# A change to a kernel

A Trainium2 kernel in raw Bass. Each change is traced through the code before it is run; then its result is given, and at the end why.

## The inputs

From the reference program:

~~~python
kernel_name = 'mk_gnn_preln_d2_gnn_r32_8e1ee1'
~~~

The reference program's inputs, by name, type and shape:

~~~text
x: float32 [256, 512]
src: int32 [4096]
dst: int32 [4096]
edge_attr_20: float32 [4096, 20]
edge_attr_4: float32 [4096, 4]
edge_weight: float32 [4096]
L0_gnn_weight: float32 [512, 512]
L0_gnn_bias: float32 [512]
L1_gnn_w_in2f_s: float32 [128, 32]
L1_gnn_w_in2f_v: float32 [128, 32]
L1_gnn_W1: float32 [20, 32]
L1_gnn_b1: float32 [32]
L1_gnn_W2: float32 [32, 192]
L1_gnn_b2: float32 [192]
L1_gnn_w_f2o1_s: float32 [64, 128]
L1_gnn_w_f2o1_v: float32 [64, 128]
L1_gnn_w_f2o2_s: float32 [128, 128]
L1_gnn_w_f2o2_v: float32 [128, 128]
~~~

## The kernel

This version passes the check below. Parts that the changes do not touch are left out, as marked.

~~~python
from contextlib import ExitStack
import math
import concourse.bass as bass
from concourse import mybir
P = 128
F32 = mybir.dt.float32
F32R = mybir.dt.float32r
BF16 = mybir.dt.bfloat16
I32 = mybir.dt.int32
ALU = mybir.AluOpType
ACT = mybir.ActivationFunctionType
NODES = 256
FEAT = 512
EDGES = 4096
B = FEAT // 4
F = 32
RADIAL = 20
NCH = NODES // P
KCH = FEAT // P
GROUPS = 4
CHUNKS = EDGES // (GROUPS * P)
TILES = GROUPS * CHUNKS
GLEN = EDGES // GROUPS
LN_EPS = 1e-5
H_SCALE = 1.0 / math.sqrt(B) / math.sqrt(2 * F)
IS3 = 1.0 / math.sqrt(3.0)
OUT_SCALE = 1.0 / math.sqrt(B)
WARM_UP = 17
LO_DVE = [2, 2, 2, 2, 1, 1, 1, 1]
W_IN_S, W_IN_V, W_O1VT, W_O2V, W_O2S, W_O1S = 0, 32, 64, 192, 320, 448
W_PACK = 576
FIL_ORDER = (0, 3, 2, 1)
def gnn_kernel(nc, x, idx, dst_row, edge_cols, radial, w1_diag, w2_diag, b2_rows, w_pack, gcn_w, gcn_b, out):
    with ExitStack() as ctx:
        def sb(name, shape, dt=F32):
            return ctx.enter_context(nc.sbuf_tensor(name, shape, dt))
        def sem(name):
            return ctx.enter_context(nc.semaphore(name))
        bank = [ctx.enter_context(nc.psum_tensor(f"bank{i}", [P, 512], F32)) for i in range(8)]
# ... lines 40 to 53 left out
        os2_ps = bank[5][:, 0:NODES]
# ... lines 55 to 66 left out
        wp = sb("wp", [P, W_PACK])
# ... lines 68 to 71 left out
        S = sb("S", [P, TILES, NODES], BF16)
        D = sb("D", [P, TILES, NODES], BF16)
        S_r = sb("S_r", [P, TILES, NODES], F32R)
        DT = sb("DT", [P, NCH, EDGES], BF16)
# ... lines 76 to 83 left out
        degs = sb("degs", [P, 2 * NCH])
        roots = sb("roots", [P, 2 * NCH])
# ... lines 86 to 99 left out
        z_abs = sb("z_abs", [P, GLEN])
        radial_sb = z_abs[0:GROUPS * RADIAL]
        z_pos = sb("z_pos", [P, GLEN])
        hid = sb("hid", [P, GLEN])
        hid_hi = sb("hid_hi", [P, GLEN], F32R)
        hid_lo = sb("hid_lo", [P, GLEN], F32R)
        h1t = hid[:].rearrange("p (c f) -> p c f", c=NCH)
        w2_sb = sb("w2_sb", [P, GROUPS * 4 * F])
        w2_hi = sb("w2_hi", [P, GROUPS * 4 * F], F32R)
        w2_lo = sb("w2_lo", [P, GROUPS * 4 * F], F32R)
        b2_hi = sb("b2_hi", [2, 4 * F], F32R)
        b2_parts = sb("b2_parts", [2, 4 * F], F32R)
        q = sb("q", [P, TILES, 4])
        QW = sb("QW", [P, TILES, 6, F])
        fil_sb = sb("fil_sb", [P, 2, GROUPS, 3, F])
        early = QW[:].rearrange("p t c f -> p (t c f)")
        gw = early[:, 0:2048].rearrange("p (k n) -> p k n", k=KCH)
        dst_b = early[:, 2048:4096].bitcast(BF16)
        free = D[:].rearrange("p t n -> p (t n)").bitcast(F32)
        M = free[:, 0:2048].rearrange("p (b t m f) -> p b t m f", b=2, t=GROUPS, m=8)
        dot3 = free[:, 2048:2432].rearrange("p (t c f) -> p t c f", t=GROUPS, c=3)
        dot2 = free[:, 2432:2560].rearrange("p (t f) -> p t f", t=GROUPS)
        out_sb = free[:, 2560:3584].rearrange("p (c f) -> p c f", c=NCH)
        M_hi, M_lo = (part[:].rearrange("p k n -> p (k n)").rearrange("p (b t m f) -> p b t m f", b=2, t=GROUPS, m=8)
                      for part in (gw_hi, gw_lo))
        wvv = sb("wvv", [P, 3, P])
        o2s = sb("o2s", [P, P])
        agg_sb = sb("agg_sb", [P, 2, NODES])
        t_abs, t_exp, t_ln, t_pos = (z_pos[:, i * NODES:(i + 1) * NODES] for i in range(4))
        os1 = sb("os1", [P, NODES])
        half = sb("half", [P, 1])
        warm = sb("warm", [P, NODES], BF16)
        half_ready, warm_ready = map(sem, ("half_ready", "warm_ready"))
        in_idx, in_x, in_edge, in_radial, in_w1 = map(sem, ("in_idx", "in_x", "in_edge", "in_radial", "in_w1"))
        in_gw, in_gw2, in_pack, in_w2, in_b2, in_bias, in_dst = map(sem, ("in_gw", "in_gw2", "in_pack", "in_w2", "in_b2", "in_bias", "in_dst"))
        out_done = sem("out_done")
# ... lines 136 to 139 left out
        count_ready, adjsum_done, adj_ready, degs_ready = map(sem, ("count_ready", "adjsum_done", "adj_ready", "degs_ready"))
        roots_ready, rsq_ready, yhi_ready, ylo_ready, conv_done = map(sem, ("roots_ready", "rsq_ready", "yhi_ready", "ylo_ready", "conv_done"))
# ... lines 142 to 148 left out
        hid_ready, hid_hi_ready, hid_lo_ready, w2_hi_ready, w2_lo_ready = map(sem, ("hid_ready", "hid_hi_ready", "hid_lo_ready", "w2_hi_ready", "w2_lo_ready"))
        b2_hi_ready, b2_ready, sign_f_ready, sign_ready = map(sem, ("b2_hi_ready", "b2_ready", "sign_f_ready", "sign_ready"))
        filsb_ready, filter1_ready, o1s_ready = map(sem, ("filsb_ready", "filter1_ready", "o1s_ready"))
        q_ready, fil_done, qw_ready = map(sem, ("q_ready", "fil_done", "qw_ready"))
        gath_done, gath_used, dot_step, m_ready, mhi_ready, mlo_ready, mlo_pool_ready, scat_hi_done, scat_lo_done = map(
            sem, ("gath_done", "gath_used", "dot_step", "m_ready", "mhi_ready", "mlo_ready", "mlo_pool_ready", "scat_hi_done", "scat_lo_done"))
        wvv_zeroed, wvv_done, wvv_ready, o2s_ready, agg_done, os1_done = map(sem, ("wvv_zeroed", "wvv_done", "wvv_ready", "o2s_ready", "agg_done", "os1_done"))
        agg_ready = [sem(f"agg{i}_ready") for i in range(2)]
        t_abs_ready, t_exp_ready, t_ln_ready, t_pos_ready, os1_ready, fin_done, os2_done, out_ready = map(
            sem, ("t_abs_ready", "t_exp_ready", "t_ln_ready", "t_pos_ready", "os1_ready", "fin_done", "os2_done", "out_ready"))
        x_v = x.rearrange("(c p) f -> p c f", p=P)
        out_v = out.rearrange("(c p) f -> p c f", p=P)
        gw_v = gcn_w.rearrange("(k p) n -> p k n", p=P)
        block = ctx.enter_context(nc.Block())
        @block.sync
        def _(sp):
            sp.dma_start(idx_i[:], idx).then_inc(in_idx, 16)
            sp.dma_start(w1_sb[:], w1_diag).then_inc(in_w1, 16)
            sp.dma_start(radial_sb, radial).then_inc(in_radial, 16)
            sp.dma_start(x_sb[:], x_v).then_inc(in_x, 16)
            sp.dma_start(edge_sb[:], edge_cols).then_inc(in_edge, 16)
            sp.dma_start(b2_sb[:], b2_rows).then_inc(in_b2, 16)
            sp.dma_start(w2_sb[:], w2_diag).then_inc(in_w2, 16)
            sp.dma_start(gw[:, 0:2], gw_v[:, 0:2]).then_inc(in_gw, 16)
            sp.dma_start(gw[:, 2:4], gw_v[:, 2:4]).then_inc(in_gw2, 16)
            sp.dma_start(bias_sb[:], gcn_b.to_broadcast([P, FEAT])).then_inc(in_bias, 16)
            sp.dma_start(wp[:], w_pack).then_inc(in_pack, 16)
            for c in range(NCH):
                sp.wait_ge(out_ready, c + 1)
                sp.dma_start(out_v[:, c, B:FEAT], out_sb[:, c, B:FEAT]).then_inc(out_done, 16)
            sp.wait_ge(out_ready, NCH + 1)
            sp.dma_start(out_v[:, :, 0:B], out_sb[:, :, 0:B]).then_inc(out_done, 16)
            sp.wait_ge(out_done, 16 * (NCH + 1))
        @block.gpsimd
        def _(pool):
            nc.gpsimd.iota(iota_b[:], [[1, NODES]], base=0, channel_multiplier=0,
                           allow_small_or_imprecise_dtypes=True).then_inc(iota_ready, 1)
            nc.gpsimd.memset(ident_wide[:], 0.0).then_inc(ident0, 1)
            pool.wait_ge(ident0, 1)
            nc.gpsimd.affine_select(out=ident_wide[:], in_=ident_wide[:], compare_op=ALU.not_equal, fill=1.0,
                                    base=P, pattern=[[-1, 3 * P]], channel_multiplier=1).then_inc(ident_ready, 1)
            nc.gpsimd.iota(node_id[:], [[P, NCH]], base=0, channel_multiplier=1,
                           allow_small_or_imprecise_dtypes=True).then_inc(iota_ready, 1)
            pool.wait_ge(ident_ready, 1)
            nc.gpsimd.tensor_copy(ident_b[:], ident).then_inc(identb_ready, 1)
            nc.gpsimd.iota(sign_f[:], [[0, P]], base=-1, channel_multiplier=2,
                           allow_small_or_imprecise_dtypes=True).then_inc(sign_f_ready, 1)
            pool.wait_ge(sign_f_ready, 1)
            nc.gpsimd.tensor_copy(sign[:], sign_f[:]).then_inc(sign_ready, 1)
            nc.gpsimd.memset(wvv[:], 0.0).then_inc(wvv_zeroed, 1)
            pool.wait_ge(in_edge, 16)
            nc.gpsimd.tensor_tensor(q[:], edge_sb[:, 0:4 * TILES].rearrange("p (t c) -> p t c", c=4),
                                    edge_sb[:, 4 * TILES:5 * TILES, None].to_broadcast([P, TILES, 4]),
                                    ALU.mult).then_inc(q_ready, 1)
            nc.gpsimd.dma_start(dst_b, dst_row.to_broadcast([P, EDGES])).then_inc(in_dst, 16)
            pool.wait_ge(in_b2, 16)
            pool.wait_ge(b2_hi_ready, 1)
            nc.gpsimd.tensor_tensor(b2_parts[:], b2_sb[:, 1], b2_hi[:].bitcast(F32), ALU.subtract).then_inc(b2_ready, 1)
            pool.wait_ge(w2_hi_ready, 1)
            nc.gpsimd.tensor_tensor(w2_lo[:], w2_sb[:], w2_hi[:].bitcast(F32), ALU.subtract).then_inc(w2_lo_ready, 1)
            for n, ready in enumerate((in_gw, in_gw2)):
                pool.wait_ge(gw_hi_ready, n + 1)
                nc.gpsimd.tensor_tensor(gw_lo[:, 2 * n:2 * n + 2], gw[:, 2 * n:2 * n + 2],
                                        gw_hi[:, 2 * n:2 * n + 2].bitcast(F32), ALU.subtract).then_inc(gw_lo_ready, 1)
            def hidden(n):
                cols = slice(512 * n, 512 * n + 512)
                pool.wait_ge(z_ln_ready, n + 1)
                nc.gpsimd.tensor_tensor(hid[:, cols], z_abs[:, cols], z_pos[:, cols], ALU.add).then_inc(hid_ready, 1)
                pool.wait_ge(hid_hi_ready, n + 1)
                nc.gpsimd.tensor_tensor(hid_lo[:, cols], hid[:, cols], hid_hi[:, cols].bitcast(F32),
                                        ALU.subtract).then_inc(hid_lo_ready, 1)
            hidden(0)
            pool.wait_ge(in_bias, 16)
            pool.wait_ge(in_x, 16)
            pool.wait_ge(stats_done, NCH)
            pool.wait_ge(h0_ready, NCH)
            nc.gpsimd.tensor_tensor(x_sb[:], x_sb[:], bias_sb[:, None, :].to_broadcast([P, NCH, FEAT]),
                                    ALU.add).then_inc(xb_ready, 1)
            hidden(1)
            pool.wait_ge(q_ready, 1)
            pool.wait_ge(gw_lo_ready, 2)
            def filters(k):
                ts = slice(k * GROUPS, (k + 1) * GROUPS)
                pool.wait_ge(filsb_ready, k + 1)
                if k == 2:
                    pool.wait_ge(dt_ready, 2 * NCH)
                nc.gpsimd.tensor_tensor(QW[:, ts, 0:5:4], fil_sb[:, k % 2, :, 0:2],
                                        q[:, ts, 0:1, None].to_broadcast([P, GROUPS, 2, F]),
                                        ALU.mult).then_inc(qw_ready, 1)
                nc.gpsimd.tensor_tensor(QW[:, ts, 1:4], fil_sb[:, k % 2, :, 2:3].to_broadcast([P, GROUPS, 3, F]),
                                        q[:, ts, 1:4, None].to_broadcast([P, GROUPS, 3, F]),
                                        ALU.mult).then_inc(qw_ready, 1)
            for k in range(4):
                filters(k)
            for k in range(CHUNKS):
                pool.wait_ge(mhi_ready, k + 1)
                if k >= 2:
                    pool.wait_ge(scat_lo_done, k - 1)
                gs = slice(LO_DVE[k], GROUPS)
                nc.gpsimd.tensor_tensor(M_lo[:, k % 2, gs], M[:, k % 2, gs], M_hi[:, k % 2, gs].bitcast(F32),
                                        ALU.subtract).then_inc(mlo_pool_ready, 1)
                if k + 4 < CHUNKS:
                    filters(k + 4)
            pool.wait_ge(in_pack, 16)
            nc.gpsimd.tensor_scalar(o2s[:], wp[:, W_O2S:W_O2S + P], OUT_SCALE, None, ALU.mult).then_inc(o2s_ready, 1)
            pool.wait_ge(o2s_ready, 1)
            nc.gpsimd.tensor_scalar(wp[F:2 * F, W_O1S:W_O1S + P], wp[F:2 * F, W_O1S:W_O1S + P], IS3, None,
                                    ALU.mult).then_inc(o1s_ready, 1)
        @block.scalar
        def _(act):
            nc.scalar.preload_act_table_set("natural_log_exp_and_others")
            act.wait_ge(in_edge, 16)
            act.wait_ge(half_ready, 1)
            b1 = edge_sb[:, 5 * TILES:5 * TILES + 1]
            def softplus_from_psum(n):
                cols = slice(512 * n, 512 * n + 512)
                act.wait_ge(z_done, n + 1)
                nc.scalar.activation(z_abs[:, cols], z_ps[n], ACT.Abs, bias=b1).then_inc(z_abs_ready, 1)
                nc.scalar.activation(z_pos[:, cols], z_ps[n], ACT.Relu, bias=b1).then_inc(z_free, 1)
            act.wait_ge(in_b2, 16)
            nc.scalar.copy(b2_hi[:], b2_sb[:, 0]).then_inc(b2_hi_ready, 1)
# ... lines 270 to 282 left out
            for n in range(2):
                cols = slice(512 * n, 512 * n + 512)
                act.wait_ge(z_abs_ready, n + 1)
                nc.scalar.activation(z_abs[:, cols], z_abs[:, cols], ACT.Exp, scale=-1.0).then_inc(z_exp_ready, 1)
            for n in range(2):
                cols = slice(512 * n, 512 * n + 512)
                act.wait_ge(z_exp_ready, n + 1)
                nc.scalar.activation(z_abs[:, cols], z_abs[:, cols], ACT.Ln, bias=half[:], scale=0.5).then_inc(z_ln_ready, 1)
            nc.scalar.preload_act_table_set("sqrt_and_others")
            def scatter_onehots(k):
                act.wait_ge(onehots_ready, k + 1)
                nc.scalar.copy(S_r[:, k * GROUPS:(k + 1) * GROUPS], S[:, k * GROUPS:(k + 1) * GROUPS]).then_inc(sr_ready, 1)
            act.wait_ge(degs_ready, 2)
            nc.scalar.activation(roots[:], degs[:], ACT.Sqrt).then_inc(roots_ready, 1)
            def high_of_hidden(n):
                cols = slice(512 * n, 512 * n + 512)
                act.wait_ge(hid_ready, n + 1)
                nc.scalar.copy(hid_hi[:, cols], hid[:, cols]).then_inc(hid_hi_ready, 1)
            high_of_hidden(0)
            def filters_out(k):
                fil = fil_ps[k % 2].rearrange("p (t h f) -> p t h f", t=GROUPS, h=4)
                act.wait_ge(fil_done, k + 1)
                if k == 0:
                    act.wait_ge(gw_lo_ready, 2)
                if k == 2:
                    act.wait_ge(dt_ready, 2 * NCH)
                if k >= 2:
                    act.wait_ge(qw_ready, 2 * k - 2)
                nc.scalar.copy(fil_sb[:, k % 2], fil[:, :, 0:3]).then_inc(filsb_ready, 1)
                nc.scalar.copy(QW[:, k * GROUPS:(k + 1) * GROUPS, 5], fil[:, :, 3]).then_inc(filter1_ready, 1)
            for k in range(4):
                scatter_onehots(k)
            high_of_hidden(1)
            filters_out(0)
            act.wait_ge(negmean1_ready, 1)
            nc.scalar.activation(h1[:, 0], x1[:, 0], ACT.Relu, bias=negmean1[:, 0:1]).then_inc(h1_ready[0], 1)
            filters_out(1)
            act.wait_ge(h1t_done, 1)
            act.wait_ge(hid_lo_ready, 2)
            nc.scalar.copy(h1t[:, 0], h1t_ps[0]).then_inc(h1t_ready[0], 1)
            for c in range(NCH):
                act.wait_ge(negmean1_ready, c + 1)
                nc.scalar.activation(squares[:, c], x1[:, c], ACT.Square, bias=negmean1[:, c:c + 1],
                                     accum_out=sumsq1[:, c:c + 1]).then_inc(sumsq1_ready, 1)
            act.wait_ge(sumsq1_ready, 2)
            act.wait_ge(eps_ready, 1)
            nc.scalar.activation(std1[:], sumsq1[:], ACT.Sqrt, bias=eps_col[:],
                                 scale=1.0 / (FEAT * H_SCALE ** 2)).then_inc(std1_ready, 1)
            for k in range(2, 4):
                filters_out(k)
            nc.scalar.preload_act_table_set("natural_log_exp_and_others")
            for k in range(CHUNKS):
                act.wait_ge(m_ready, k + 1)
                if k >= 2:
                    act.wait_ge(scat_hi_done, k - 1)
                nc.scalar.copy(M_hi[:, k % 2], M[:, k % 2]).then_inc(mhi_ready, 1)
                if k + 4 < CHUNKS:
                    filters_out(k + 4)
                    scatter_onehots(k + 4)
            act.wait_ge(wvv_zeroed, 1)
            act.wait_ge(wvv_done, 1)
            nc.scalar.mul(wvv[2 * F:P, 0:3:2], wvv_ps[2 * F:P, None, :].to_broadcast([2 * F, 2, P]),
                          OUT_SCALE).then_inc(wvv_ready, 1)
            nc.scalar.mul(wvv[0:2 * F, 1], wvv_ps[0:2 * F], OUT_SCALE).then_inc(wvv_ready, 1)
            act.wait_ge(agg_done, 1)
            nc.scalar.copy(agg_sb[:, 0], agg_ps[0]).then_inc(agg_ready[0], 1)
            act.wait_ge(os1_done, 1)
            nc.scalar.activation(t_abs, os1_ps, ACT.Abs).then_inc(t_abs_ready, 1)
            act.wait_ge(t_abs_ready, 1)
            nc.scalar.activation(t_exp, t_abs, ACT.Exp, scale=-1.0).then_inc(t_exp_ready, 1)
            act.wait_ge(t_exp_ready, 1)
            nc.scalar.activation(t_ln, t_exp, ACT.Ln, bias=half[:], scale=0.5).then_inc(t_ln_ready, 1)
        @block.vector
        def _(dve):
# ... lines 357 to 359 left out
            dve.wait_ge(in_idx, 16)
            nc.vector.tensor_copy(idx_b[:], idx_i[:, :, None].to_broadcast([P, 2 * TILES, 2])).then_inc(idxb_ready, 1)
            dve.wait_ge(idxb_ready, 1)
            dve.wait_ge(iota_ready, 1)
            def onehots(k):
                for side, hot in enumerate((S, D)):
                    first = side * TILES + k * GROUPS
                    last = nc.vector.tensor_tensor(
                        hot[:, k * GROUPS:(k + 1) * GROUPS].rearrange("p t (n two) -> p t n two", two=2),
                        idx_b[:, first:first + GROUPS, None, :].to_broadcast([P, GROUPS, NODES // 2, 2]),
                        iota_b[:, None, :].to_broadcast([P, GROUPS, NODES]).rearrange("p t (n two) -> p t n two", two=2),
                        ALU.is_equal)
                last.then_inc(onehots_ready, 1)
            onehots(0)
            onehots(1)
# ... lines 375 to 380 left out
            dve.wait_ge(mv_done, NCH)
            nc.vector.tensor_scalar(negmean[:], mv[:, :, 0], -1.0, None, ALU.mult).then_inc(negmean_ready, 1)
            for k in range(2, CHUNKS):
                onehots(k)
            def low_of_h0t(c):
                dve.wait_ge(h0t_ready, c + 1)
                nc.vector.tensor_tensor(h0t_lo[:, c], h0t_ps[c], h0t_hi[:, c].bitcast(F32),
                                        ALU.subtract).then_inc(h0t_lo_ready, 1)
            def gather_onehots(n):
                edges, c = slice((n // NCH) * 2048, (n // NCH) * 2048 + 2048), n % NCH
                nc.vector.tensor_scalar(DT[:, c, edges], dst_b[:, edges], node_id[:, c:c + 1], None,
                                        ALU.is_equal).then_inc(dt_ready, 1)
# ... lines 393 to 397 left out
            for c in range(NCH):
                nc.vector.tensor_scalar(count_b[:, c], count_ps[c], 1.0, None, ALU.min).then_inc(count_ready, 1)
            low_of_h0t(1)
            gather_onehots(1)
            dve.wait_ge(adjsum_done, 1)
            dve.wait_ge(ident_ready, 1)
            for c in range(NCH):
                nc.vector.scalar_tensor_tensor(out=adj[:, c], in0=adj_ps[c], scalar=1.0,
                                               in1=ident_wide[:, P - P * c:3 * P - P * c], op0=ALU.min, op1=ALU.add,
                                               accum_out=degs[:, c:c + 1]).then_inc(adj_ready, 1)
            dve.wait_ge(adj_ready, NCH)
            nc.vector.scalar_tensor_tensor(out=degs[:, NCH:2 * NCH], in0=mv[:, :, 1], scalar=LN_EPS,
                                           in1=degs[:, 0:NCH], op0=ALU.add, op1=ALU.mult).then_inc(degs_ready, 2)
            dve.wait_ge(roots_ready, 1)
            nc.vector.reciprocal(rsq[:], roots[:]).then_inc(rsq_ready, 1)
            dve.wait_ge(rsq_ready, 1)
            for c in range(NCH):
                if c == 1:
                    gather_onehots(2)
                    gather_onehots(3)
                dve.wait_ge(y_done, c + 1)
                scale = rsq[:, NCH + c:NCH + c + 1]
                nc.vector.tensor_scalar(y_hi[:, c], y_ps[c], scale, None, ALU.mult).then_inc(yhi_ready, 1)
                dve.wait_ge(yhi_ready, c + 1)
                nc.vector.scalar_tensor_tensor(out=y_lo[:, c], in0=y_ps[c], scalar=scale,
                                               in1=y_hi[:, c].bitcast(F32), op0=ALU.mult,
                                               op1=ALU.subtract).then_inc(ylo_ready, 1)
            dve.wait_ge(xb_ready, 1)
            for c in range(NCH):
# ... lines 427 to 429 left out
                                               accum_out=sum1[:, c:c + 1]).then_inc(x1_ready, 1)
                dve.wait_ge(x1_ready, c + 1)
                nc.vector.tensor_scalar(negmean1[:, c:c + 1], sum1[:, c:c + 1], -1.0 / FEAT, None,
                                        ALU.mult).then_inc(negmean1_ready, 1)
            dve.wait_ge(negmean1_ready, 2)
            nc.vector.tensor_scalar(h1[:, 1], x1[:, 1], negmean1[:, 1:2], 0.0, ALU.add, ALU.max).then_inc(h1_ready[1], 1)
            dve.wait_ge(h1t_done, 2)
            dve.wait_ge(hid_lo_ready, 2)
            nc.vector.tensor_copy(h1t[:, 1], h1t_ps[1]).then_inc(h1t_ready[1], 1)
            dve.wait_ge(std1_ready, 1)
            nc.vector.reciprocal(rstd1[:], std1[:]).then_inc(rstd1_ready, 1)
            dve.wait_ge(rstd1_ready, 1)
            dve.wait_ge(h_done, NCH)
            for c in range(NCH):
                nc.vector.tensor_scalar(H_part[:, 0, c], h_ps[:, c * P:(c + 1) * P], rstd1[:, c:c + 1], None,
                                        ALU.mult).then_inc(H_part_ready, 1)
            for c in range(NCH):
                dve.wait_ge(H_part_ready, c + 1)
# ... lines 448 to 453 left out
            nc.vector.tensor_tensor(H_part[:, 2], H_rest[:], H_part[:, 1], ALU.subtract).then_inc(H_part_ready, 1)
            def low_parts(k):
                b = k % 2
                dve.wait_ge(mhi_ready, k + 1)
                if k >= 2:
                    dve.wait_ge(scat_lo_done, k - 1)
                gs = slice(0, LO_DVE[k])
                nc.vector.tensor_tensor(M_lo[:, b, gs], M[:, b, gs], M_hi[:, b, gs].bitcast(F32),
                                        ALU.subtract).then_inc(mlo_ready, 1)
            def messages(k):
                ts = slice(k * GROUPS, (k + 1) * GROUPS)
                b = k % 2
# ... lines 466 to 474 left out
                nc.vector.tensor_tensor(dot3, gath[:, :, 1:4], q[:, ts, 1:4, None].to_broadcast([P, GROUPS, 3, F]),
                                        ALU.mult).then_inc(dot_step, 1)
                dve.wait_ge(qw_ready, 2 * k + 2)
                nc.vector.tensor_tensor(M[:, b, :, 3:8:2], gath[:, :, 1:4],
                                        QW[:, ts, 4:5].to_broadcast([P, GROUPS, 3, F]), ALU.mult)
                dve.wait_ge(dot_step, 3 * k + 1)
                nc.vector.tensor_tensor(dot2, dot3[:, :, 0], dot3[:, :, 1], ALU.add).then_inc(dot_step, 1)
                nc.vector.tensor_tensor(M[:, b, :, 0:8:2], gath[:, :, 0:1].to_broadcast([P, GROUPS, 4, F]),
                                        QW[:, ts, 0:4], ALU.mult).then_inc(gath_used, 1)
                dve.wait_ge(dot_step, 3 * k + 2)
                nc.vector.tensor_tensor(dot2, dot2, dot3[:, :, 2], ALU.add).then_inc(dot_step, 1)
                if k >= 1:
                    low_parts(k - 1)
                dve.wait_ge(dot_step, 3 * k + 3)
                dve.wait_ge(filter1_ready, k + 1)
                nc.vector.tensor_tensor(M[:, b, :, 1], dot2, QW[:, ts, 5], ALU.mult).then_inc(m_ready, 1)
            for k in range(CHUNKS):
                messages(k)
            low_parts(CHUNKS - 1)
            dve.wait_ge(agg_done, 2)
            nc.vector.tensor_copy(agg_sb[:, 1], agg_ps[1]).then_inc(agg_ready[1], 1)
            dve.wait_ge(t_abs_ready, 1)
            nc.vector.tensor_scalar(t_pos, os1_ps, 0.0, None, ALU.max).then_inc(t_pos_ready, 1)
            def vector_parts(c):
                dve.wait_ge(fin_done, c + 1)
                nc.vector.tensor_tensor(out_sb[:, c, B:FEAT].rearrange("p (d c) -> p d c", c=3),
                                        fin_ps[c][:, B:FEAT].rearrange("p (c d) -> p d c", c=3),
                                        x1[:, c, B:FEAT].rearrange("p (d c) -> p d c", c=3),
                                        ALU.add).then_inc(out_ready, 1)
            vector_parts(0)
            dve.wait_ge(t_pos_ready, 1)
            dve.wait_ge(t_ln_ready, 1)
            nc.vector.tensor_tensor(os1[:], t_ln, t_pos, ALU.add).then_inc(os1_ready, 1)
            vector_parts(1)
            dve.wait_ge(os2_done, 1)
            nc.vector.tensor_tensor(out_sb[:, :, 0:B], os2_ps.rearrange("p (c d) -> p c d", c=NCH), x1[:, :, 0:B],
                                    ALU.add).then_inc(out_ready, 1)
        @block.tensor
        def _(pe):
            def count(k):
                pe.wait_ge(onehots_ready, k + 1)
                for g in range(GROUPS):
                    t = k * GROUPS + g
                    for c in range(NCH):
                        last = nc.tensor.matmul(count_ps[c], S[:, t, c * P:(c + 1) * P], D[:, t],
                                                start=t == 0, stop=t == TILES - 1)
                if k == CHUNKS - 1:
                    last.then_inc(counts_done, 1)
            pe.wait_ge(warm_ready, 1)
            for _ in range(WARM_UP):
# ... lines 525 to 528 left out
            for n in range(2):
                nc.tensor.matmul(z_ps[n], w1_sb[:], radial_sb[:, 512 * n:512 * n + 512], start=True,
                                 stop=True).then_inc(z_done, 1)
            pe.wait_ge(ident_ready, 1)
            for c in range(NCH):
                pe.wait_ge(h0_ready, c + 1)
                for k in range(KCH):
                    last = nc.tensor.transpose(h0t_ps[c][:, k * P:(k + 1) * P], h0[:, c, k * P:(k + 1) * P], ident)
                last.then_inc(h0t_done, 1)
            for k in range(1, CHUNKS):
                count(k)
# ... lines 540 to 557 left out
            for c in range(NCH):
                nc.tensor.matmul(adj_ps[c], ident_b[:], count_b[:, c], start=True, stop=False)
                for j in range(NCH):
                    last = nc.tensor.matmul(adj_ps[c][:, j * P:(j + 1) * P], count_b[:, j, c * P:(c + 1) * P],
                                            ident_b[:], start=False, stop=j == NCH - 1)
            last.then_inc(adjsum_done, 1)
            convolve_weights(0, 2)
            for n in range(3):
                convolve_weights(1, n)
            def convolve(j):
                for part in (y_hi, y_lo):
                    pe.wait_ge(yhi_ready if part is y_hi else ylo_ready, j + 1)
                    for c in range(NCH):
                        last = nc.tensor.matmul(conv_ps[c], adj[:, j, c * P:(c + 1) * P], part[:, j],
                                                start=j == 0 and part is y_hi, stop=j == NCH - 1 and part is y_lo)
                        if j == NCH - 1 and part is y_lo:
                            last.then_inc(conv_done, 1)
            def filter_out(k):
                pe.wait_ge(hid_hi_ready, k // 4 + 1)
                pe.wait_ge(hid_lo_ready, k // 4 + 1)
                if k == 0:
                    pe.wait_ge(z_free, 2)
                    pe.wait_ge(w2_hi_ready, 1)
                    pe.wait_ge(w2_lo_ready, 1)
                    pe.wait_ge(b2_ready, 1)
                    pe.wait_ge(sign_ready, 1)
                if k >= 2:
                    pe.wait_ge(filter1_ready, k - 1)
                for n, (a, b) in enumerate(((hid_hi, w2_hi), (hid_lo, w2_hi), (hid_hi, w2_lo))):
                    nc.tensor.matmul(fil_ps[k % 2], a[:, k * P:(k + 1) * P], b[:], start=n == 0, stop=False)
                nc.tensor.matmul(fil_ps[k % 2], sign[:], b2_parts[:, None, :].to_broadcast([2, GROUPS, 4 * F]),
                                 start=False, stop=True).then_inc(fil_done, 1)
            convolve(0)
            filter_out(0)
            convolve(1)
            filter_out(1)
            pe.wait_ge(in_pack, 16)
            pe.wait_ge(ylo_ready, 2)
            nc.tensor.matmul(wvv_ps, wp[:, W_O1VT:W_O1VT + P], wp[:, W_O2V:W_O2V + P], start=True,
                             stop=True).then_inc(wvv_done, 1)
            for c in range(NCH):
                pe.wait_ge(h1_ready[c], 1)
                for n in range(4):
                    part = h1[:, c, 0:B] if n == 0 else h1[:, c, B + n - 1:FEAT:3]
                    last = nc.tensor.transpose(h1t_ps[c][:, n * P:(n + 1) * P], part, ident)
                last.then_inc(h1t_done, 1)
            pe.wait_ge(ylo_ready, 2)
            for c in range(NCH):
                pe.wait_ge(h1t_ready[c], 1)
                for n in range(4):
                    w = wp[:, W_IN_S:W_IN_S + F] if n == 0 else wp[:, W_IN_V:W_IN_V + F]
                    last = nc.tensor.matmul(h_ps[:, c * P + n * F:c * P + (n + 1) * F],
                                            h1t[:, c, n * P:(n + 1) * P], w, start=True, stop=True)
                last.then_inc(h_done, 1)
            for k in range(2, 4):
                filter_out(k)
            def gather(k):
                if k == 0:
                    pe.wait_ge(H_part_ready, 4)
                    pe.wait_ge(dt_ready, 2 * NCH)
                if k >= 2:
                    pe.wait_ge(gath_used, k - 1)
                for g in range(GROUPS):
                    t = k * GROUPS + g
                    for n in range(3 * NCH):
                        c, part = n % NCH, n // NCH
                        last = nc.tensor.matmul(gath_ps[k % 2][:, g * P:(g + 1) * P], DT[:, c, t * P:(t + 1) * P],
                                                H_part[:, part, c], start=n == 0, stop=n == 3 * NCH - 1)
                last.then_inc(gath_done, 1)
            def scatter(k, part):
                if part is M_hi:
                    pe.wait_ge(mhi_ready, k + 1)
                    pe.wait_ge(sr_ready, k + 1)
                else:
                    pe.wait_ge(mlo_ready, k + 1)
                    pe.wait_ge(mlo_pool_ready, k + 1)
                for half_ in range(2):
                    for g in range(GROUPS):
                        t = k * GROUPS + g
                        rows = part[:, k % 2, g, 4 * half_:4 * half_ + 4].rearrange("p m f -> p (m f)")
                        last = nc.tensor.matmul(agg_ps[half_], rows, S_r[:, t],
                                                start=t == 0 and part is M_hi,
                                                stop=t == TILES - 1 and part is M_lo)
                    if k == CHUNKS - 1 and part is M_lo:
                        last.then_inc(agg_done, 1)
                if not (k == CHUNKS - 1 and part is M_lo):
                    last.then_inc(scat_hi_done if part is M_hi else scat_lo_done, 1)
            gather(0)
            gather(1)
            filter_out(4)
            for k in range(CHUNKS):
                if k + 2 < CHUNKS:
                    gather(k + 2)
                if k >= 1:
                    scatter(k - 1, M_lo)
                scatter(k, M_hi)
                if k + 5 < CHUNKS:
                    filter_out(k + 5)
            scatter(CHUNKS - 1, M_lo)
            pe.wait_ge(agg_ready[0], 1)
            pe.wait_ge(o1s_ready, 1)
            nc.tensor.matmul(os1_ps, wp[:, W_O1S:W_O1S + P], agg_sb[:, 0], start=True,
                             stop=True).then_inc(os1_done, 1)
            pe.wait_ge(wvv_ready, 2)
            pe.wait_ge(o2s_ready, 1)
            pe.wait_ge(agg_ready[1], 1)
            for c in range(NCH):
                nodes = slice(c * P, (c + 1) * P)
                nc.tensor.matmul(fin_ps[c][:, B:2 * B], agg_sb[:, 0, nodes], wvv[:, 0], start=True, stop=True)
                nc.tensor.matmul(fin_ps[c][:, 2 * B:4 * B], agg_sb[:, 1, nodes],
                                 wvv[:, 1:3].rearrange("p d n -> p (d n)"), start=True,
                                 stop=True).then_inc(fin_done, 1)
            pe.wait_ge(os1_ready, 1)
            for c in range(NCH):
                last = nc.tensor.matmul(os2_ps[:, c * P:(c + 1) * P], os1[:, c * P:(c + 1) * P], o2s[:], start=True,
                                        stop=True)
            last.then_inc(os2_done, 1)
_INS = ["x", "idx", "dst_row", "edge_cols", "radial", "w1_diag", "w2_diag", "b2_rows", "w_pack", "gcn_w", "gcn_b"]
def lay_out(i):
    import numpy as np
    def tiles(a):
        a = np.asarray(a)
        a = a.reshape((GROUPS, CHUNKS, P) + a.shape[1:])
        a = np.moveaxis(a, (2, 1, 0), (0, 1, 2))
        return np.ascontiguousarray(a.reshape((P, TILES) + a.shape[3:]))
    src, dst = np.asarray(i["src"]), np.asarray(i["dst"])
    w1 = np.asarray(i["L1_gnn_W1"])
    w1_diag = np.zeros((GROUPS * RADIAL, P), w1.dtype)
    for g in range(GROUPS):
        w1_diag[g * RADIAL:(g + 1) * RADIAL, g * F:(g + 1) * F] = w1
    w2 = np.asarray(i["L1_gnn_W2"]).reshape(F, F, 6)[:, :, list(FIL_ORDER)]
    w2 = w2.transpose(0, 2, 1).reshape(F, 4 * F)
    w2_diag = np.zeros((P, GROUPS * 4 * F), w2.dtype)
    for g in range(GROUPS):
        w2_diag[g * F:(g + 1) * F, g * 4 * F:(g + 1) * 4 * F] = w2
    b2 = np.asarray(i["L1_gnn_b2"]).reshape(F, 6)[:, list(FIL_ORDER)].T.reshape(4 * F)
    b2_rows = np.zeros((2, 2, 4 * F), b2.dtype)
    b2_rows[:, 0] = b2
    b2_rows[1, 1] = b2
    pack = np.zeros((P, W_PACK), w1.dtype)
    pack[:, W_IN_S:W_IN_S + F] = i["L1_gnn_w_in2f_s"]
    pack[:, W_IN_V:W_IN_V + F] = i["L1_gnn_w_in2f_v"]
    pack[:, W_O1VT:W_O1VT + P] = np.tile(np.asarray(i["L1_gnn_w_f2o1_v"]).T, (1, 2))
    pack[:, W_O2V:W_O2V + P] = i["L1_gnn_w_f2o2_v"]
    pack[:, W_O2S:W_O2S + P] = i["L1_gnn_w_f2o2_s"]
    pack[0:2 * F, W_O1S:W_O1S + P] = i["L1_gnn_w_f2o1_s"]
    return {
        "x": np.asarray(i["x"]),
        "idx": np.concatenate([tiles(src), tiles(dst)], axis=1),
        "dst_row": dst.reshape(GROUPS, CHUNKS, P).transpose(1, 0, 2).reshape(1, EDGES),
        "edge_cols": np.concatenate([tiles(i["edge_attr_4"]).reshape(P, 4 * TILES), tiles(i["edge_weight"]),
                                     np.tile(np.asarray(i["L1_gnn_b1"]), GROUPS)[:, None]], axis=1),
        "radial": np.asarray(i["edge_attr_20"]).reshape(GROUPS, GLEN, RADIAL).transpose(0, 2, 1).reshape(-1, GLEN),
        "w1_diag": w1_diag,
        "w2_diag": w2_diag,
        "b2_rows": b2_rows,
        "w_pack": pack,
        "gcn_w": np.asarray(i["L0_gnn_weight"]),
        "gcn_b": np.asarray(i["L0_gnn_bias"]).reshape(1, FEAT),
    }
def kernel(**inputs):
# ... lines 719 to 724 left out
    for name in _INS:
        a = np.ascontiguousarray(laid[name])
        arrays[f"in_{name}"] = a
        args.append(nc.dram_tensor(f"in_{name}", a.shape, mybir.dt.from_np(a.dtype), kind="ExternalInput").ap())
    out = nc.dram_tensor("out_x", (NODES, FEAT), F32, kind="ExternalOutput").ap()
# ... lines 730 to 733 left out
~~~

## The check

Each version is built for the chip and then run in the instruction-level simulator with its race detector on. The run must end, and the outputs must be finite and agree with the reference within bounds. A version can fail by a data race, a semaphore race, a deadlock, NaN or inf, wrong values, a read of memory that it has not written, or a refusal by the build. The simulator fills memory that was never written with NaN and refuses most reads of bytes that still belong to an earlier tile.

## Change 1, to the kernel above

~~~diff
--- before.py
+++ after.py
@@ -26,7 +26,7 @@
 IS3 = 1.0 / math.sqrt(3.0)
 OUT_SCALE = 1.0 / math.sqrt(B)
 WARM_UP = 17
-LO_DVE = [2, 2, 2, 2, 1, 1, 1, 1]
+LO_DVE = [2, 2, 2, 2, 1, 1, 1, 3]
 W_IN_S, W_IN_V, W_O1VT, W_O2V, W_O2S, W_O1S = 0, 32, 64, 192, 320, 448
 W_PACK = 576
 FIL_ORDER = (0, 3, 2, 1)
@@ -103,7 +103,6 @@
         hid = sb("hid", [P, GLEN])
         hid_hi = sb("hid_hi", [P, GLEN], F32R)
         hid_lo = sb("hid_lo", [P, GLEN], F32R)
-        h1t = hid[:].rearrange("p (c f) -> p c f", c=NCH)
         w2_sb = sb("w2_sb", [P, GROUPS * 4 * F])
         w2_hi = sb("w2_hi", [P, GROUPS * 4 * F], F32R)
         w2_lo = sb("w2_lo", [P, GROUPS * 4 * F], F32R)
@@ -114,19 +113,19 @@
         fil_sb = sb("fil_sb", [P, 2, GROUPS, 3, F])
         early = QW[:].rearrange("p t c f -> p (t c f)")
         gw = early[:, 0:2048].rearrange("p (k n) -> p k n", k=KCH)
-        dst_b = early[:, 2048:4096].bitcast(BF16)
+        dst_b = early[:, 4096:6144].bitcast(BF16)
         free = D[:].rearrange("p t n -> p (t n)").bitcast(F32)
         M = free[:, 0:2048].rearrange("p (b t m f) -> p b t m f", b=2, t=GROUPS, m=8)
         dot3 = free[:, 2048:2432].rearrange("p (t c f) -> p t c f", t=GROUPS, c=3)
         dot2 = free[:, 2432:2560].rearrange("p (t f) -> p t f", t=GROUPS)
         out_sb = free[:, 2560:3584].rearrange("p (c f) -> p c f", c=NCH)
+        h1t = out_sb
         M_hi, M_lo = (part[:].rearrange("p k n -> p (k n)").rearrange("p (b t m f) -> p b t m f", b=2, t=GROUPS, m=8)
                       for part in (gw_hi, gw_lo))
         wvv = sb("wvv", [P, 3, P])
         o2s = sb("o2s", [P, P])
         agg_sb = sb("agg_sb", [P, 2, NODES])
         t_abs, t_exp, t_ln, t_pos = (z_pos[:, i * NODES:(i + 1) * NODES] for i in range(4))
-        os1 = sb("os1", [P, NODES])
         half = sb("half", [P, 1])
         warm = sb("warm", [P, NODES], BF16)
         half_ready, warm_ready = map(sem, ("half_ready", "warm_ready"))
@@ -154,8 +153,8 @@
             sem, ("gath_done", "gath_used", "dot_step", "m_ready", "mhi_ready", "mlo_ready", "mlo_pool_ready", "scat_hi_done", "scat_lo_done"))
         wvv_zeroed, wvv_done, wvv_ready, o2s_ready, agg_done, os1_done = map(sem, ("wvv_zeroed", "wvv_done", "wvv_ready", "o2s_ready", "agg_done", "os1_done"))
         agg_ready = [sem(f"agg{i}_ready") for i in range(2)]
-        t_abs_ready, t_exp_ready, t_ln_ready, t_pos_ready, os1_ready, fin_done, os2_done, out_ready = map(
-            sem, ("t_abs_ready", "t_exp_ready", "t_ln_ready", "t_pos_ready", "os1_ready", "fin_done", "os2_done", "out_ready"))
+        t_abs_ready, t_exp_ready, t_ln_ready, t_pos_ready, fin_done, os2_done, out_ready = map(
+            sem, ("t_abs_ready", "t_exp_ready", "t_ln_ready", "t_pos_ready", "fin_done", "os2_done", "out_ready"))
         x_v = x.rearrange("(c p) f -> p c f", p=P)
         out_v = out.rearrange("(c p) f -> p c f", p=P)
         gw_v = gcn_w.rearrange("(k p) n -> p k n", p=P)
@@ -210,27 +209,36 @@
                 pool.wait_ge(gw_hi_ready, n + 1)
                 nc.gpsimd.tensor_tensor(gw_lo[:, 2 * n:2 * n + 2], gw[:, 2 * n:2 * n + 2],
                                         gw_hi[:, 2 * n:2 * n + 2].bitcast(F32), ALU.subtract).then_inc(gw_lo_ready, 1)
-            def hidden(n):
+            for n in range(2):
                 cols = slice(512 * n, 512 * n + 512)
                 pool.wait_ge(z_ln_ready, n + 1)
                 nc.gpsimd.tensor_tensor(hid[:, cols], z_abs[:, cols], z_pos[:, cols], ALU.add).then_inc(hid_ready, 1)
+            def low_of_hidden(n):
+                cols = slice(512 * n, 512 * n + 512)
+                pool.wait_ge(hid_ready, n + 1)
                 pool.wait_ge(hid_hi_ready, n + 1)
                 nc.gpsimd.tensor_tensor(hid_lo[:, cols], hid[:, cols], hid_hi[:, cols].bitcast(F32),
                                         ALU.subtract).then_inc(hid_lo_ready, 1)
-            hidden(0)
+            low_of_hidden(0)
             pool.wait_ge(in_bias, 16)
             pool.wait_ge(in_x, 16)
             pool.wait_ge(stats_done, NCH)
             pool.wait_ge(h0_ready, NCH)
             nc.gpsimd.tensor_tensor(x_sb[:], x_sb[:], bias_sb[:, None, :].to_broadcast([P, NCH, FEAT]),
                                     ALU.add).then_inc(xb_ready, 1)
-            hidden(1)
+            low_of_hidden(1)
+            pool.wait_ge(in_pack, 16)
+            nc.gpsimd.tensor_scalar(o2s[:], wp[:, W_O2S:W_O2S + P], OUT_SCALE, None, ALU.mult).then_inc(o2s_ready, 1)
+            pool.wait_ge(o2s_ready, 1)
+            nc.gpsimd.tensor_scalar(wp[F:2 * F, W_O1S:W_O1S + P], wp[F:2 * F, W_O1S:W_O1S + P], IS3, None,
+                                    ALU.mult).then_inc(o1s_ready, 1)
+            pool.wait_ge(o1s_ready, 1)
             pool.wait_ge(q_ready, 1)
             pool.wait_ge(gw_lo_ready, 2)
             def filters(k):
                 ts = slice(k * GROUPS, (k + 1) * GROUPS)
                 pool.wait_ge(filsb_ready, k + 1)
-                if k == 2:
+                if k == 5:
                     pool.wait_ge(dt_ready, 2 * NCH)
                 nc.gpsimd.tensor_tensor(QW[:, ts, 0:5:4], fil_sb[:, k % 2, :, 0:2],
                                         q[:, ts, 0:1, None].to_broadcast([P, GROUPS, 2, F]),
@@ -249,11 +257,6 @@
                                         ALU.subtract).then_inc(mlo_pool_ready, 1)
                 if k + 4 < CHUNKS:
                     filters(k + 4)
-            pool.wait_ge(in_pack, 16)
-            nc.gpsimd.tensor_scalar(o2s[:], wp[:, W_O2S:W_O2S + P], OUT_SCALE, None, ALU.mult).then_inc(o2s_ready, 1)
-            pool.wait_ge(o2s_ready, 1)
-            nc.gpsimd.tensor_scalar(wp[F:2 * F, W_O1S:W_O1S + P], wp[F:2 * F, W_O1S:W_O1S + P], IS3, None,
-                                    ALU.mult).then_inc(o1s_ready, 1)
         @block.scalar
         def _(act):
             nc.scalar.preload_act_table_set("natural_log_exp_and_others")
@@ -292,19 +295,20 @@
             def scatter_onehots(k):
                 act.wait_ge(onehots_ready, k + 1)
                 nc.scalar.copy(S_r[:, k * GROUPS:(k + 1) * GROUPS], S[:, k * GROUPS:(k + 1) * GROUPS]).then_inc(sr_ready, 1)
-            act.wait_ge(degs_ready, 2)
-            nc.scalar.activation(roots[:], degs[:], ACT.Sqrt).then_inc(roots_ready, 1)
             def high_of_hidden(n):
                 cols = slice(512 * n, 512 * n + 512)
                 act.wait_ge(hid_ready, n + 1)
                 nc.scalar.copy(hid_hi[:, cols], hid[:, cols]).then_inc(hid_hi_ready, 1)
             high_of_hidden(0)
+            high_of_hidden(1)
+            act.wait_ge(degs_ready, 2)
+            nc.scalar.activation(roots[:], degs[:], ACT.Sqrt).then_inc(roots_ready, 1)
             def filters_out(k):
                 fil = fil_ps[k % 2].rearrange("p (t h f) -> p t h f", t=GROUPS, h=4)
                 act.wait_ge(fil_done, k + 1)
                 if k == 0:
                     act.wait_ge(gw_lo_ready, 2)
-                if k == 2:
+                if k == 5:
                     act.wait_ge(dt_ready, 2 * NCH)
                 if k >= 2:
                     act.wait_ge(qw_ready, 2 * k - 2)
@@ -312,13 +316,11 @@
                 nc.scalar.copy(QW[:, k * GROUPS:(k + 1) * GROUPS, 5], fil[:, :, 3]).then_inc(filter1_ready, 1)
             for k in range(4):
                 scatter_onehots(k)
-            high_of_hidden(1)
-            filters_out(0)
             act.wait_ge(negmean1_ready, 1)
             nc.scalar.activation(h1[:, 0], x1[:, 0], ACT.Relu, bias=negmean1[:, 0:1]).then_inc(h1_ready[0], 1)
+            filters_out(0)
             filters_out(1)
             act.wait_ge(h1t_done, 1)
-            act.wait_ge(hid_lo_ready, 2)
             nc.scalar.copy(h1t[:, 0], h1t_ps[0]).then_inc(h1t_ready[0], 1)
             for c in range(NCH):
                 act.wait_ge(negmean1_ready, c + 1)
@@ -331,13 +333,15 @@
             for k in range(2, 4):
                 filters_out(k)
             nc.scalar.preload_act_table_set("natural_log_exp_and_others")
+            filters_out(4)
             for k in range(CHUNKS):
                 act.wait_ge(m_ready, k + 1)
                 if k >= 2:
                     act.wait_ge(scat_hi_done, k - 1)
                 nc.scalar.copy(M_hi[:, k % 2], M[:, k % 2]).then_inc(mhi_ready, 1)
+                if k + 5 < CHUNKS:
+                    filters_out(k + 5)
                 if k + 4 < CHUNKS:
-                    filters_out(k + 4)
                     scatter_onehots(k + 4)
             act.wait_ge(wvv_zeroed, 1)
             act.wait_ge(wvv_done, 1)
@@ -412,9 +416,6 @@
             nc.vector.reciprocal(rsq[:], roots[:]).then_inc(rsq_ready, 1)
             dve.wait_ge(rsq_ready, 1)
             for c in range(NCH):
-                if c == 1:
-                    gather_onehots(2)
-                    gather_onehots(3)
                 dve.wait_ge(y_done, c + 1)
                 scale = rsq[:, NCH + c:NCH + c + 1]
                 nc.vector.tensor_scalar(y_hi[:, c], y_ps[c], scale, None, ALU.mult).then_inc(yhi_ready, 1)
@@ -433,9 +434,10 @@
                                         ALU.mult).then_inc(negmean1_ready, 1)
             dve.wait_ge(negmean1_ready, 2)
             nc.vector.tensor_scalar(h1[:, 1], x1[:, 1], negmean1[:, 1:2], 0.0, ALU.add, ALU.max).then_inc(h1_ready[1], 1)
+            gather_onehots(2)
             dve.wait_ge(h1t_done, 2)
-            dve.wait_ge(hid_lo_ready, 2)
             nc.vector.tensor_copy(h1t[:, 1], h1t_ps[1]).then_inc(h1t_ready[1], 1)
+            gather_onehots(3)
             dve.wait_ge(std1_ready, 1)
             nc.vector.reciprocal(rstd1[:], std1[:]).then_inc(rstd1_ready, 1)
             dve.wait_ge(rstd1_ready, 1)
@@ -502,9 +504,6 @@
                                         x1[:, c, B:FEAT].rearrange("p (d c) -> p d c", c=3),
                                         ALU.add).then_inc(out_ready, 1)
             vector_parts(0)
-            dve.wait_ge(t_pos_ready, 1)
-            dve.wait_ge(t_ln_ready, 1)
-            nc.vector.tensor_tensor(os1[:], t_ln, t_pos, ALU.add).then_inc(os1_ready, 1)
             vector_parts(1)
             dve.wait_ge(os2_done, 1)
             nc.vector.tensor_tensor(out_sb[:, :, 0:B], os2_ps.rearrange("p (c d) -> p c d", c=NCH), x1[:, :, 0:B],
@@ -588,8 +587,8 @@
                 nc.tensor.matmul(fil_ps[k % 2], sign[:], b2_parts[:, None, :].to_broadcast([2, GROUPS, 4 * F]),
                                  start=False, stop=True).then_inc(fil_done, 1)
             convolve(0)
+            convolve(1)
             filter_out(0)
-            convolve(1)
             filter_out(1)
             pe.wait_ge(in_pack, 16)
             pe.wait_ge(ylo_ready, 2)
@@ -645,14 +644,15 @@
             gather(0)
             gather(1)
             filter_out(4)
+            filter_out(5)
             for k in range(CHUNKS):
                 if k + 2 < CHUNKS:
                     gather(k + 2)
                 if k >= 1:
                     scatter(k - 1, M_lo)
                 scatter(k, M_hi)
-                if k + 5 < CHUNKS:
-                    filter_out(k + 5)
+                if k + 6 < CHUNKS:
+                    filter_out(k + 6)
             scatter(CHUNKS - 1, M_lo)
             pe.wait_ge(agg_ready[0], 1)
             pe.wait_ge(o1s_ready, 1)
@@ -667,10 +667,12 @@
                 nc.tensor.matmul(fin_ps[c][:, 2 * B:4 * B], agg_sb[:, 1, nodes],
                                  wvv[:, 1:3].rearrange("p d n -> p (d n)"), start=True,
                                  stop=True).then_inc(fin_done, 1)
-            pe.wait_ge(os1_ready, 1)
-            for c in range(NCH):
-                last = nc.tensor.matmul(os2_ps[:, c * P:(c + 1) * P], os1[:, c * P:(c + 1) * P], o2s[:], start=True,
-                                        stop=True)
+            pe.wait_ge(t_pos_ready, 1)
+            pe.wait_ge(t_ln_ready, 1)
+            for c in range(NCH):
+                for term in (t_pos, t_ln):
+                    last = nc.tensor.matmul(os2_ps[:, c * P:(c + 1) * P], term[:, c * P:(c + 1) * P], o2s[:],
+                                            start=term is t_pos, stop=term is t_ln)
             last.then_inc(os2_done, 1)
 _INS = ["x", "idx", "dst_row", "edge_cols", "radial", "w1_diag", "w2_diag", "b2_rows", "w_pack", "gcn_w", "gcn_b"]
 def lay_out(i):
~~~

### Trace

1. The hunks in order.
- `LO_DVE[7]` goes from 1 to 3.
- `h1t` leaves `hid` and becomes `out_sb`, inside the bytes of `D`.
- `dst_b` moves from `early[:, 2048:4096]` to `early[:, 4096:6144]`, inside `QW`.
- `os1` and `os1_ready` go.
- Pool computes both halves of `hid` first, then each low part; `o2s` and the `wp` scaling move before the filters. The `dt_ready` wait moves from k == 2 to k == 5, in Pool and ACT.
- ACT: both `high_of_hidden` precede the roots; `h1[:, 0]` precedes `filters_out(0)`; `filters_out` from 4 on runs one trip earlier; a `hid_lo_ready` wait goes.
- DVE: `gather_onehots(2)` and `(3)` move later; a `hid_lo_ready` wait and the `os1` add go.
- PE: `convolve(1)` precedes `filter_out(0)`; `filter_out(5)` precedes the loop; `os2_ps` accumulates `t_pos` and `t_ln`.

2. Does the split of `M_lo` still cover everything? For k = 7, DVE writes groups 0:3 and Pool 3:4. `scatter(7, M_lo)` waits `mlo_ready` 8 and `mlo_pool_ready` 8. The pieces are disjoint and nonempty.

3. Does the new `h1t` overwrite live one-hots? `free[:, 2560:3584]` is bf16 5120..7167 of `D`, tiles 20 to 27. Their readers are `count(5)` and `count(6)`. The transposes that raise `h1t_done` follow the counts on PE, and the Trainium skill states that matmuls start and complete in program order. ACT waits `h1t_done` 1 and DVE 2. DVE's own one-hot writes reached PE through `onehots_ready`. `M`, `dot3` and `dot2` end at 2560, so they do not meet `h1t`. The later `out_sb` writes are on DVE, after `dve.wait_ge(h_done, NCH)`, which follows the last PE read of `h1t`. The shape is still [P, 2, 512] F32. Closed.

4. With `h1t` out of `hid`, is either dropped `hid_lo_ready` wait needed elsewhere? `filter_out(4)` waits for both `hid_hi_ready` 2 and `hid_lo_ready` 2 itself. DVE's `t_pos` writes `z_pos[:, 768:1024]`, which Pool read for `hid`. ACT passes `hid_ready` 2 in `high_of_hidden(1)` before it makes `t_abs`, and DVE waits `t_abs_ready`, so that read is ordered.

5. Does `dst_b` meet `QW` writes too early? `QW` has 32 × 192 = 6144 words per partition, so the new range ends exactly at the end. 2048 words hold 4096 bf16, the `EDGES` count. A chunk k covers words 768k to 768k+767: k = 4 ends at 3840, and k = 5 covers 3840..4607 and meets 4096. Both writers of k = 5 wait `dt_ready` 4 (Pool in `filters(5)`, ACT in `filters_out(5)`), and later k follow in queue order. The region under `gw`, words 0:2048, still waits `gw_lo_ready` 2 at k = 0; the tighter users of `gw` are unchanged. The DMA into `dst_b` precedes the filter writes from k = 5 on through `in_dst` and `dt_ready`; the `in_dst` wait sits in left-out lines.

6. Does the earlier ACT wait on `hid_ready` 2 make a cycle with the roots? Pool needs `z_ln_ready` 1 and 2, issued earlier by ACT, and `gw_hi_ready`, whose producer is left out. No printed ACT line after the roots raises it, and `degs` on DVE needs nothing printed that follows on ACT. `low_of_hidden(0)` then needs `hid_hi_ready` 1, already issued. `xb_ready` follows. No cycle is visible.

7. Does `h1[:, 0]` before `filters_out(0)` block? `negmean1_ready` 1 needs `xb_ready` and the convolution; PE now runs `convolve(0)` and `convolve(1)` before `filter_out(0)`, so it needs no filter. The convolutions need `roots_ready`, given earlier by ACT. `filter_out(0)` and `(1)` then need Pool's low part 1. `filters_out(0)` proceeds, followed by `h1t_ready[0]`, which PE needs for `h_done`. `h1_ready[0]` no longer implies that `fil_ps[0]` was read; the transposes into `h1t_ps` are safe only if the banks differ. The bank map is left out. `fil_ps[1]` was already live there in the passing code.

8. The delayed `gather_onehots(2)` and `(3)` on DVE: (2) needs nothing pending; (3) follows `h1t_done` 2, which needs `h1_ready[1]`, issued earlier. `gather(0)` waits `dt_ready` 4. No printed step before it depends on the gather. Closed by DVE order.

9. The filter pipeline by hand.
- Before the loop: PE `filter_out(4)` waits `filter1_ready` 3 and `(5)` waits 4; ACT gives these in `filters_out(2)` and `(3)`. ACT `filters_out(4)` waits `fil_done` 5 and `qw_ready` 6, from Pool `filters(2)`. All precede the message loop.
- ACT k = 0: `M_hi`, then `filters_out(5)` with `fil_done` 6, `qw_ready` 8 (Pool's four early filters) and `dt_ready` 4. All available.
- PE k = 0: `gather(2)`, `scatter(0, M_hi)`, `filter_out(6)` with `filter1_ready` 5, given by `filters_out(4)`.
- ACT k = 1: `filters_out(6)` needs `fil_done` 7 and `qw_ready` 10; Pool gave the latter in trip 0, after `mhi_ready` 1. Good.
- PE k = 1: `filter_out(7)` needs `filter1_ready` 6, from ACT trip 0.
- ACT k = 2: `filters_out(7)` needs `qw_ready` 12 from Pool trip 1, after `mhi_ready` 2. Good. Trip 3 only copies the scatter one-hots.
- DVE `messages(7)` needs `qw_ready` 16 from Pool trip 3. Good.
`fil_sb[k % 2]` is rewritten only after `qw_ready` 2k-2, the end of `filters(k-2)`, and `fil_ps[k % 2]` only after `filter1_ready` k-1, which follows both ACT reads. No cycle, no overwrite.

10. The moved `o2s` and `wp` work on Pool: `in_pack` is raised by SP, whose loads have no earlier waits. The in-place scaling touches columns 448:576, while PE reads columns 0:320 early. `os1_ps` still waits `o1s_ready`, and `os2` follows `o2s_ready` on PE. Operands are SBUF, legal for Pool.

11. Does the accumulation give the same `os2`? The matmul is linear, so `t_pos` and `t_ln` summed equal the old `os1` product. `term is t_pos` compares the very objects in the tuple, so flags are start on the first and stop on the second. c = 0 finishes both before c = 1 starts; the Trainium skill states that a start clears bits over the bank, not data, so column half 0 survives. Writers of `t_pos` (DVE) and `t_ln` (ACT) are awaited by PE. No printed line still names `os1` as a buffer or `os1_ready`.

12. Bank 5 at that point: the old wait also implied `vector_parts(0)` was read. Now `os2` may run beside DVE reading `fin_ps[0]`, which collides only if that lies in bank 5. The map of `fin_ps` is left out. Earlier readers of messages, filters and `agg_ps` precede `t_pos_ready` or `t_ln_ready` on their queues.

13. Weighing: no printed line shows a fault. The riskiest accesses are `h1t` over `D`, closed by `h1t_done` behind the counts and by `h_done`, and `dst_b`, closed by `if k == 5`. What remains is a PSUM sharing in left-out lines, a possible race on bank 5 or on `fil_ps[0]`. The forecast is a pass.

Verdict before the run: it passes the check (chance of passing: 82 in 100).

### Result

The version passed the check.

## Why change 1 passed

A near version failed with a data race:

~~~text
RaceCondition: Serialization hazard (Pool instruction with Q7 core 0 reading SBUF partitions 32-47 then Pool instruction with Q7 core 2 reading SBUF partitions 32-47): the earlier instruction is Pool instruction #36 and engine Pool is only synchronized with Pool instructions through #35 when the current instruction issues; two Q7 cores both reading, or both writing, the same 16 SBUF partitions at the same time can corrupt data and hang the Pool engine (seen on trn2 hardware). Make the Pool engine wait for the earlier instruction's completion before it issues the current one.
Earlier instruction:
[cut]
~~~

From that version to this one:

~~~diff
--- before.py
+++ after.py
@@ -228,4 +228,10 @@
                                     ALU.add).then_inc(xb_ready, 1)
             low_of_hidden(1)
+            pool.wait_ge(in_pack, 16)
+            nc.gpsimd.tensor_scalar(o2s[:], wp[:, W_O2S:W_O2S + P], OUT_SCALE, None, ALU.mult).then_inc(o2s_ready, 1)
+            pool.wait_ge(o2s_ready, 1)
+            nc.gpsimd.tensor_scalar(wp[F:2 * F, W_O1S:W_O1S + P], wp[F:2 * F, W_O1S:W_O1S + P], IS3, None,
+                                    ALU.mult).then_inc(o1s_ready, 1)
+            pool.wait_ge(o1s_ready, 1)
             pool.wait_ge(q_ready, 1)
             pool.wait_ge(gw_lo_ready, 2)
@@ -241,11 +247,6 @@
                                         q[:, ts, 1:4, None].to_broadcast([P, GROUPS, 3, F]),
                                         ALU.mult).then_inc(qw_ready, 1)
-            for k in range(5):
+            for k in range(4):
                 filters(k)
-            pool.wait_ge(in_pack, 16)
-            nc.gpsimd.tensor_scalar(o2s[:], wp[:, W_O2S:W_O2S + P], OUT_SCALE, None, ALU.mult).then_inc(o2s_ready, 1)
-            pool.wait_ge(o2s_ready, 1)
-            nc.gpsimd.tensor_scalar(wp[F:2 * F, W_O1S:W_O1S + P], wp[F:2 * F, W_O1S:W_O1S + P], IS3, None,
-                                    ALU.mult).then_inc(o1s_ready, 1)
             for k in range(CHUNKS):
                 pool.wait_ge(mhi_ready, k + 1)
@@ -255,6 +256,6 @@
                 nc.gpsimd.tensor_tensor(M_lo[:, k % 2, gs], M[:, k % 2, gs], M_hi[:, k % 2, gs].bitcast(F32),
                                         ALU.subtract).then_inc(mlo_pool_ready, 1)
-                if k + 5 < CHUNKS:
-                    filters(k + 5)
+                if k + 4 < CHUNKS:
+                    filters(k + 4)
         @block.scalar
         def _(act):
~~~

The place that could most easily break is the scaling of `wp[F:2 * F, ...]`, which starts at partition 32. Pool cores are counted from the operand's start partition, so core 0 reads partitions 32-47 there. The next full-height Pool instruction, `tensor_tensor(QW[:, ts, 0:5:4], ...)` in `filters(0)`, has core 2 on the same partitions. Pool program order does not order the cores. `pool.wait_ge(o1s_ready, 1)` makes Pool wait for the scaling to complete before `filters(0)`. On the other side, `pool.wait_ge(o2s_ready, 1)` orders the full-height `o2s` operation before the scaling.

In the near version the scaling stood after `for k in range(5)`, with no `o1s_ready` wait on Pool; the next Pool compute was the full-height `M_lo` subtraction, behind `mhi_ready` alone. The message's core 0 then core 2 on "partitions 32-47" fits that pair, likely the scaling as #36; only the earlier instructions, through #35, were waited for.

In the kernel before the change the scaling was Pool's last instruction, so nothing followed it. The deciding rule, that two Q7 cores must not both read the same 16 partitions at once, comes from the message. The Trainium skill adds that consecutive Pool instructions are no barrier between cores.

On a chip. No chip run of this version is shown, and a pass in the simulator leaves that open.

The trace in hindsight. The forecast was right, but no step reached the riskiest point. Step 10 handles the moved Pool work with "Operands are SBUF, legal for Pool": true, yet it looks at neither the start partition 32 nor the next Pool instruction, so `pool.wait_ge(o1s_ready, 1)` goes unnamed. Steps 3, 5, 9 and 11 close other real risks, with numbers that recount correctly.

Step 9 is false in one phrase: "Trip 3 only copies the scatter one-hots". ACT trip 3 also runs `nc.scalar.copy(M_hi[:, k % 2], M[:, k % 2])`.

Steps 5, 6, 7 and 12 rested partly on left-out lines: the `in_dst` wait, the `gw_hi_ready` producer and the bank map. The pass settles, for the simulator, their doubts about `fil_ps[0]` and bank 5.

To carry over. When a Pool instruction on a partition slice that starts above 0 is moved in front of other Pool work, check that a wait or an explicit drain on Pool covers it before any later Pool instruction in which another Q7 core reads, or writes, the same 16 partitions as it does, and that earlier Pool instructions of that kind are covered before it too.
